# Fewer DMAs for building the stacked q/k operands and the max rows in the sync engine's attention pipeline

A Trainium2 kernel in raw Bass, reviewed for correctness before it was run.

## The reference

~~~python
import numpy as np
import jax
import jax.numpy as jnp
def _softmax(x, axis=-1):
    return jax.nn.softmax(x, axis=axis)
def _gelu(x):
    return jax.nn.gelu(x, approximate=True)
def _silu(x):
    return jax.nn.silu(x)
def _sigmoid(x):
    return jax.nn.sigmoid(x)
def _layernorm(x, axis=-1, eps=1e-05):
    m = jnp.mean(x, axis=axis, keepdims=True)
    v = jnp.var(x, axis=axis, keepdims=True)
    return (x - m) / jnp.sqrt(v + eps)
def _scatter_add(tgt, idx, src, axis=0):
    return tgt.at[idx].add(src)
def _segment_sum(src, seg, n):
    return jax.ops.segment_sum(src, seg, n)
kernel_name = 'mk_conv_attn_hybrid_d2_conv_nchw512_r4_289ad9'
def setup_inputs(seed: int=0):
    np.random.seed(seed)
    _w = jnp.asarray
    def _rec_inputs():
        import jax
        import jax.numpy as jnp
        _gk = jax.random.key(seed)
        x = -0.000125 + 0.9999 * jax.random.normal(jax.random.fold_in(_gk, 1), (16, 128, 16, 16), jnp.float32)
        return x
    x = _rec_inputs()
    def _L0_conv_setup():
        import jax, jax.numpy as jnp
        import numpy as np
        B, C, H, W = (16, 128, 16, 16)
        D = C // 8
        key = jax.random.key(seed)
        ks = jax.random.split(key, 8)
        s = 0.02
        x = jax.random.normal(ks[0], (B, C, H, W), dtype=jnp.float32)
        Wq = jax.random.normal(ks[1], (D, C), dtype=jnp.float32) * s
        bq = jnp.zeros((D,), dtype=jnp.float32)
        Wk = jax.random.normal(ks[2], (D, C), dtype=jnp.float32) * s
        bk = jnp.zeros((D,), dtype=jnp.float32)
        Wv = jax.random.normal(ks[3], (C, C), dtype=jnp.float32) * s
        bv = jnp.zeros((C,), dtype=jnp.float32)
        gamma = jnp.full((1,), 0.5, dtype=jnp.float32)
        return {'x': x, 'Wq': Wq, 'bq': bq, 'Wk': Wk, 'bk': bk, 'Wv': Wv, 'bv': bv, 'gamma': gamma}
    _L0_conv_all = _L0_conv_setup()
    _L0_conv_in = {k: v for k, v in _L0_conv_all.items() if k in ('Wq', 'bq', 'Wk', 'bk', 'Wv', 'bv', 'gamma')}
    del _L0_conv_all
    def _L1_attn_setup():
        import jax, jax.numpy as jnp
        import numpy as np
        HIDDEN = 128
        NUM_HEADS = 8
        HEAD_DIM = HIDDEN // NUM_HEADS
        SCALE = float(np.sqrt(HEAD_DIM))
        key = jax.random.key(seed)
        ks = jax.random.split(key, 5)
        B, S = (4, 512)
        x = jax.random.normal(ks[0], (B, S, HIDDEN), dtype=jnp.float32)
        w_std = 1.0 / np.sqrt(HIDDEN)
        Wq = jax.random.normal(ks[1], (HIDDEN, HIDDEN), dtype=jnp.float32) * w_std
        Wk = jax.random.normal(ks[2], (HIDDEN, HIDDEN), dtype=jnp.float32) * w_std
        Wv = jax.random.normal(ks[3], (HIDDEN, HIDDEN), dtype=jnp.float32) * w_std
        Wo = jax.random.normal(ks[4], (HIDDEN, HIDDEN), dtype=jnp.float32) * w_std
        return {'x': x, 'Wq': Wq, 'Wk': Wk, 'Wv': Wv, 'Wo': Wo}
    _L1_attn_all = _L1_attn_setup()
    _L1_attn_in = {k: v for k, v in _L1_attn_all.items() if k in ('Wq', 'Wk', 'Wv', 'Wo')}
    del _L1_attn_all
    def _L1_ffn_setup():
        import jax, jax.numpy as jnp
        import numpy as np
        B, S, D = (4, 512, 128)
        E, H, K = (8, 256, 2)
        def _moe_forward(x, router_w, router_b, w1, b1, wg, bg, wv, bv, w2, b2):
            b, s, d = x.shape
            xf = x.reshape(-1, d)
            T = xf.shape[0]
            scores = xf @ router_w + router_b
            probs = jax.nn.softmax(scores, axis=-1)
            topk_p, topk_i = jax.lax.top_k(probs, K)
            gates = jnp.zeros((T, E), xf.dtype).at[jnp.arange(T)[:, None], topk_i].set(topk_p)
            h = jnp.einsum('td,edh->teh', xf, w1) + b1[None]
            gated = jax.nn.silu(jnp.einsum('teh,ehf->tef', h, wg) + bg[None]) * (jnp.einsum('teh,ehf->tef', h, wv) + bv[None])
            y = jnp.einsum('tef,efd->ted', gated, w2) + b2[None]
            out = jnp.einsum('ted,te->td', y, gates)
            return out.reshape(b, s, d)
        key = jax.random.key(seed)
        ks = jax.random.split(key, 8)
        s_in = 0.02
        return {'x': jax.random.normal(ks[0], (B, S, D), jnp.float32), 'router_w': jax.random.normal(ks[1], (D, E), jnp.float32) * s_in, 'router_b': jnp.zeros((E,), jnp.float32), 'w1': jax.random.normal(ks[2], (E, D, H), jnp.float32) * s_in, 'b1': jnp.zeros((E, H), jnp.float32), 'wg': jax.random.normal(ks[3], (E, H, H), jnp.float32) * s_in, 'bg': jnp.zeros((E, H), jnp.float32), 'wv': jax.random.normal(ks[4], (E, H, H), jnp.float32) * s_in, 'bv': jnp.zeros((E, H), jnp.float32), 'w2': jax.random.normal(ks[5], (E, H, D), jnp.float32) * s_in, 'b2': jnp.zeros((E, D), jnp.float32)}
    _L1_ffn_all = _L1_ffn_setup()
    _L1_ffn_in = {k: v for k, v in _L1_ffn_all.items() if k in ('router_w', 'router_b', 'w1', 'b1', 'wg', 'bg', 'wv', 'bv', 'w2', 'b2')}
    del _L1_ffn_all
    return {'x': x, 'L0_conv_Wq': _L0_conv_in['Wq'], 'L0_conv_bq': _L0_conv_in['bq'], 'L0_conv_Wk': _L0_conv_in['Wk'], 'L0_conv_bk': _L0_conv_in['bk'], 'L0_conv_Wv': _L0_conv_in['Wv'], 'L0_conv_bv': _L0_conv_in['bv'], 'L0_conv_gamma': _L0_conv_in['gamma'], 'L1_attn_Wq': _L1_attn_in['Wq'], 'L1_attn_Wk': _L1_attn_in['Wk'], 'L1_attn_Wv': _L1_attn_in['Wv'], 'L1_attn_Wo': _L1_attn_in['Wo'], 'L1_ffn_router_w': _L1_ffn_in['router_w'], 'L1_ffn_router_b': _L1_ffn_in['router_b'], 'L1_ffn_w1': _L1_ffn_in['w1'], 'L1_ffn_b1': _L1_ffn_in['b1'], 'L1_ffn_wg': _L1_ffn_in['wg'], 'L1_ffn_bg': _L1_ffn_in['bg'], 'L1_ffn_wv': _L1_ffn_in['wv'], 'L1_ffn_bv': _L1_ffn_in['bv'], 'L1_ffn_w2': _L1_ffn_in['w2'], 'L1_ffn_b2': _L1_ffn_in['b2']}
def reference(x, L0_conv_Wq, L0_conv_bq, L0_conv_Wk, L0_conv_bk, L0_conv_Wv, L0_conv_bv, L0_conv_gamma, L1_attn_Wq, L1_attn_Wk, L1_attn_Wv, L1_attn_Wo, L1_ffn_router_w, L1_ffn_router_b, L1_ffn_w1, L1_ffn_b1, L1_ffn_wg, L1_ffn_bg, L1_ffn_wv, L1_ffn_bv, L1_ffn_w2, L1_ffn_b2):
    import jax
    import jax.numpy as jnp
    def _L0_conv_ref(x, Wq, bq, Wk, bk, Wv, bv, gamma):
        import jax, jax.numpy as jnp
        import numpy as np
        B, C, H, W = (16, 128, 16, 16)
        D = C // 8
        b, c, h, w = x.shape
        n = h * w
        xf = x.reshape(b, c, n)
        q = jnp.einsum('bcn,dc->bdn', xf, Wq) + bq[None, :, None]
        k = jnp.einsum('bcn,dc->bdn', xf, Wk) + bk[None, :, None]
        v = jnp.einsum('bcn,oc->bon', xf, Wv) + bv[None, :, None]
        vk = jnp.einsum('bcn,bdn->bcd', v, k)
        out = jnp.einsum('bcd,bdn->bcn', vk, q)
        out = out.reshape(b, c, h, w)
        return gamma * out + x
    def _L1_attn_ref(x, Wq, Wk, Wv, Wo):
        import jax, jax.numpy as jnp
        import numpy as np
        HIDDEN = 128
        NUM_HEADS = 8
        HEAD_DIM = HIDDEN // NUM_HEADS
        SCALE = float(np.sqrt(HEAD_DIM))
        B, S, D = x.shape
        H, Hd = (NUM_HEADS, HEAD_DIM)
        q = (x @ Wq.T).reshape(B, S, H, Hd).transpose(0, 2, 1, 3)
        k = (x @ Wk.T).reshape(B, S, H, Hd).transpose(0, 2, 1, 3)
        v = (x @ Wv.T).reshape(B, S, H, Hd).transpose(0, 2, 1, 3)
        attn = jnp.einsum('bhqd,bhkd->bhqk', q, k) / SCALE
        attn = jax.nn.softmax(attn, axis=-1)
        out = jnp.einsum('bhqk,bhkd->bhqd', attn, v)
        out = out.transpose(0, 2, 1, 3).reshape(B, S, D)
        return out @ Wo.T
    def _L1_ffn_ref(x, router_w, router_b, w1, b1, wg, bg, wv, bv, w2, b2):
        import jax, jax.numpy as jnp
        import numpy as np
        B, S, D = (4, 512, 128)
        E, H, K = (8, 256, 2)
        def _moe_forward(x, router_w, router_b, w1, b1, wg, bg, wv, bv, w2, b2):
            b, s, d = x.shape
            xf = x.reshape(-1, d)
            T = xf.shape[0]
            scores = xf @ router_w + router_b
            probs = jax.nn.softmax(scores, axis=-1)
            topk_p, topk_i = jax.lax.top_k(probs, K)
            gates = jnp.zeros((T, E), xf.dtype).at[jnp.arange(T)[:, None], topk_i].set(topk_p)
            h = jnp.einsum('td,edh->teh', xf, w1) + b1[None]
            gated = jax.nn.silu(jnp.einsum('teh,ehf->tef', h, wg) + bg[None]) * (jnp.einsum('teh,ehf->tef', h, wv) + bv[None])
            y = jnp.einsum('tef,efd->ted', gated, w2) + b2[None]
            out = jnp.einsum('ted,te->td', y, gates)
            return out.reshape(b, s, d)
        return _moe_forward(x, router_w, router_b, w1, b1, wg, bg, wv, bv, w2, b2)
    def _gn(v, G=32, eps=1e-05):
        B_, C_, H_, W_ = v.shape
        g = v.reshape(B_, G, C_ // G, H_, W_)
        m = jnp.mean(g, axis=(2, 3, 4), keepdims=True)
        s = jnp.var(g, axis=(2, 3, 4), keepdims=True)
        return ((g - m) / jnp.sqrt(s + eps)).reshape(v.shape)
    def _ln_c(v, eps=1e-06):
        m = jnp.mean(v, axis=1, keepdims=True)
        s = jnp.var(v, axis=1, keepdims=True)
        return (v - m) / jnp.sqrt(s + eps)
    def _ln_t(v, eps=1e-05):
        m = jnp.mean(v, axis=-1, keepdims=True)
        s = jnp.var(v, axis=-1, keepdims=True)
        return (v - m) / jnp.sqrt(s + eps)
    def _to_tokens(v):
        B_, C_, H_, W_ = v.shape
        return v.reshape(B_, C_, H_ * W_).transpose(0, 2, 1)
    def _from_tokens(t, like):
        B_, C_, H_, W_ = like.shape
        return t.transpose(0, 2, 1).reshape(B_, C_, H_, W_)
    x = x + _L0_conv_ref(_gn(x), L0_conv_Wq, L0_conv_bq, L0_conv_Wk, L0_conv_bk, L0_conv_Wv, L0_conv_bv, L0_conv_gamma)
    t = _to_tokens(x)
    t = t + _L1_attn_ref(_ln_t(t), L1_attn_Wq, L1_attn_Wk, L1_attn_Wv, L1_attn_Wo)
    t = t + _L1_ffn_ref(_ln_t(t), L1_ffn_router_w, L1_ffn_router_b, L1_ffn_w1, L1_ffn_b1, L1_ffn_wg, L1_ffn_bg, L1_ffn_wv, L1_ffn_bv, L1_ffn_w2, L1_ffn_b2)
    x = _from_tokens(t, x)
    return x
_drawn_inputs = setup_inputs
def setup_inputs(seed=0):
    import zlib
    import numpy as np
    out = dict(_drawn_inputs(seed))
    spreads = {'L0_conv_bq': (0.0, 0.1),
     'L0_conv_bk': (0.0, 0.1),
     'L0_conv_bv': (0.0, 0.1),
     'L1_ffn_router_b': (0.0, 0.8),
     'L1_ffn_b1': (0.0, 0.8),
     'L1_ffn_bg': (0.0, 0.8),
     'L1_ffn_bv': (0.0, 0.8),
     'L1_ffn_b2': (0.0, 2.0)}
    factors = {'L1_ffn_router_w': 7.192,
     'L1_ffn_w1': 8.0,
     'L1_ffn_wg': 8.0,
     'L1_ffn_wv': 8.0,
     'L1_ffn_w2': 8.0}
    for name, (base, spread) in spreads.items():
        noise = np.random.default_rng([zlib.crc32(name.encode()), seed]).standard_normal(out[name].shape)
        drawn = base * np.exp(spread * noise) if base else spread * noise
        out[name] = jnp.asarray(drawn.astype(out[name].dtype))
    for name, factor in factors.items():
        out[name] = (out[name] * factor).astype(out[name].dtype)
    return out
~~~

## The kernel before

This version passed the check below.

Parts that the change does not touch are left out, as marked.

~~~python
from contextlib import ExitStack
import concourse.bass as bass
import numpy as np
from concourse import mybir
F32 = mybir.dt.float32
F32R = mybir.dt.float32r
BF16 = mybir.dt.bfloat16
U32 = mybir.dt.uint32
I32 = mybir.dt.int32
ALU = mybir.AluOpType
ACT = mybir.ActivationFunctionType
AX = mybir.AxisListType
B = 16
C = 128
N = 256
P = 128
TPB = N // P
NT = B * TPB
TOK = B * N
KD = 16
H = 8
HD = 16
E = 8
TOP = 2
FF = 256
GN_EPS = 1e-5
LN_EPS = 1e-5
SCALE = 0.25
RING = 3
STACK = 6 * HD
QROWS = STACK + 3
LOADS = 6
PART = 32
ROW = C + 2
PAIR = 2 * P
SLOTS = TOK + PAIR
MAXT = TOK // PAIR
ST = 39
assert ST >= (TOP * TOK + E * (PAIR - 1)) // PAIR
LANES = 12
WORDS = -(-ST // 8)
ROUTE = 22
GN = ((0, 1), (1, 4), (4, 8), (8, B))
RAMP = 4
LAST_GROUP = RAMP + 1
EXPERT_AT = {2: 2, 3: 3, 4: 6, 5: 9, 6: 12, 7: 16}
SPARE = ST - TOP * TOK // PAIR
PADS = E + SPARE
FIRST_COLS = (("gavg", P), ("ident", P), ("wkv", C + KD), ("wq", KD), ("bkv", C + KD), ("bq", 1), ("gamma", 1))
LATER_COLS = (("lower", P), ("awq", C), ("awk", C), ("awv", C), ("awo", 2 * C), ("rw", E), ("rb", E),
              ("target", 2 * NT), ("prefer", E), ("first_slot", E), ("step", MAXT), ("upto", E * E),
              ("tile_no", ST), ("powers", 8))
N_FIRST = sum(n for _, n in FIRST_COLS)
N_COLS = N_FIRST + sum(n for _, n in LATER_COLS)
def need(eng, sem, items, per=1, cap=None):
    v = items * per
    if isinstance(v, int):
        if cap is not None:
            v = min(v, cap * per)
        if v <= 0:
            return
    eng.wait_ge(sem, v)
def done(eng, sem, images, per=1, extra=0):
    v = images * per + extra
    if isinstance(v, int):
        v = min(v, B * per)
        if v <= 0:
            return
    eng.wait_ge(sem, v)
def waits_after(eng, met, waits, most=None):
    values = []
    for _, items, *more in waits:
        per = more[0] if more else 1
        v = items * per + (more[1] if len(more) > 1 else 0)
        if not isinstance(v, int):
            eng.lower_val(v)
        elif most is not None:
            v = min(v, most * per)
        values.append(v)
# ... lines 80 to 85 left out
def need_after(eng, met, *waits):
    waits_after(eng, met, waits)
def part(t, a):
    return t[:, a:6 - a:5 - 2 * a, :]
def halves(t):
    return t[:].rearrange("p (a n) -> p a n", a=2)
def live(b):
    return not isinstance(b, int) or 0 <= b < B
def within(j):
    return not isinstance(j, int) or 0 <= j < ST
def pick(t, i, n=1):
    return t[:, bass.ds(i, n), :].rearrange("p a n -> p (a n)")
def front(b):
    return RAMP <= b < B
def steps(eng, step, last, first=RAMP - 1):
    for t in range(first, last):
        step(t, t % 2)
def expert_words(eng, packed):
    return [eng.value_load(packed[0:1, g:g + 1], min_val=0, max_val=E ** 8 - 1) for g in range(WORDS)]
def expert_of(eng, words, j):
    return eng.snap((words[j // 8] // E ** (j % 8)) % E)
def constants():
    row = np.arange(P)
    pad = np.zeros((PADS + 1, PAIR, ROW), np.float32)
    pad.view(np.uint32)[PADS] = 0x3F803F80
    pad.view(np.uint32)[:PADS, :, C + 1] = TOP * TOK + np.arange(PADS * PAIR).reshape(PADS, PAIR)
    tok = NT * row[:, None, None] + np.arange(NT)[None, None, :] + TOK * np.arange(TOP)[None, :, None]
    tables = {
        "gavg": np.kron(np.eye(P // 4), np.full((4, 4), 0.25)), "ident": np.eye(P),
# ... lines 115 to 120 left out
    tables["target"] = tok.reshape(P, -1).astype(np.uint32).view(np.float32)
    return tables, pad
def hybrid_block(nc, x, cols, w1_t, b1, wg, bg, wv, bv2, w2, b2, pad, out):
    ctx = ExitStack()
    with ctx:
        def sb(name, shape, dt=F32):
            return ctx.enter_context(nc.sbuf_tensor(name, shape, dt))
        def ps(name, shape, dt=F32):
            return ctx.enter_context(nc.psum_tensor(name, shape, dt))
        def sem(name):
            return ctx.enter_context(nc.semaphore(name))
        X = sb("X", [P, B, N])
        T = sb("T", [P, NT, C])
        A = sb("A", [P, E, 2 * FF])
# ... lines 135 to 170 left out
        mparts = [sb(f"mparts{p}", [P, 3, H * TPB], BF16) for p in range(2)]
        mrow = [sb(f"mrow{p}", [3 * H * TPB, P], BF16) for p in range(2)]
        oT = [sb(f"oT{p}", [P, 16, 32]) for p in range(2)]
        rden = [sb(f"rden{p}", [P, 16]) for p in range(2)]
# ... lines 175 to 217 left out
        table_b = sb("table_b", [P, ST], I32)
        qst = sb("qst", [P, RING, H * N], BF16)
        kst = sb("kst", [P, RING, H * N], BF16)
        vring = sb("vring", [P, RING, TPB * C])
        prob = sb("prob", [P, H, TPB, N])
        MX = [ps(f"MX{i}", [P, 2, N]) for i in range(2)]
        EX = [ps(f"EX{i}", [P, 2, N]) for i in range(2)]
        PV = ps("PV", [P, 2, N])
        W = [ps(f"W{i}", [P, 512]) for i in range(3)]
        scr = nc.dram_tensor("qk_parts", (B, 6, P, N), BF16, kind="Internal").ap()
        slots = nc.dram_tensor("slots", (E * SLOTS + SPARE * PAIR, ROW), F32, kind="Internal").ap()
        res = nc.dram_tensor("res", (TOP * TOK + PADS * PAIR, C), F32, kind="Internal").ap()
# ... lines 230 to 246 left out
        def pair_of_rows(t, flat):
            return t[:].rearrange(flat)[:, 0:2 * ROW].rearrange("p (k c) -> p k c", c=ROW)
        xt_more = sb("xt_more", [P, LANES - 6, 2, ROW])
        xt = ([pair_of_rows(t, "p k n -> p (k n)") for t in kvT] + [pair_of_rows(t, "p a r -> p (a r)") for t in oT]
# ... lines 251 to 277 left out
        fin = [t[:].rearrange("p r n -> p (r n)").bitcast(F32)[:, 0:B // 2 * N].rearrange("p (b n) -> p b n", n=N)
               for t in (qst, kst)]
        names = """one_ld x_ld0 x_ld1 x_ld2 x_ld3 warm_ok f_ld c_ld z_pool z_dve g_bn g_ag g_sq g_m2 g_mm g_all g_sqm g_var
            g_eps g_rstd g_shift idb_ok xn_ok xs_ok kv_mm kv_ok q_mm q_ok vk_mm vk_ok out_mm x1_ok
            t1_mm T_ok bn1 agg1 nm1_ok ve1_ok rs1_ok nb1_ok tn1_ok t2_mm xnT_ok qk_mm hi_ok rest_ok
            mid_ok lo_ok v_mm v_ok vaug_ok parts_st stack_ld mx_mm mx_ok mp0 mr0 mp1 mp2 mT_mm mT_ok
            mrow_ld ex_mm ex_ok pv_mm oT_ok rden_ok onrm_ok ao_ok wo_mm t2_ok bn2 agg2 nm2_ok ve2_ok
            rs2_ok nb2_ok tn2_ok t3_mm x2T_ok rt_mm lg_ok z_cum ones_ok w_ld fold_ld0 fold_ld1 fold_ld2 fold_ld3 fold_ld4 fold_ld5 fold_ld6 fold_ld7 bgv_ld bgvT_mm bgvT_ok
            fold_mm A_ok fbias_mm brow_ok browT_mm bias_ok route lexp_ok rank_mm copy_ok tag_ok gate_ok
            row_st0 row_st1 cend_ok cnt_mm cnt_ok tab tab_ok pad_st pad2_st slot_ld0 slot_ld1
            slot_ld2 slot_ld3 slot_ld4 slot_ld5 slot_ld6 slot_ld7 slot_ld8 slot_ld9 slot_ld10 slot_ld11 xT_mm xT_ok Ae_ok gate_mm val_mm sg_ok gT_ok
            y_mm yb_ok ys_ok b2_ld res_st0 res_st1 res_st2 res_st3 sum fin_mm fin_ok out_st
            y_ld0 y_ld1 y_ld2 y_ld3""".split()
        s = {n: sem(n) for n in names}
        def pad_slots(eng, experts, pad_ok):
            eng.wait_ge(s["cnt_ok"], 1)
            for e in experts:
                n_e = eng.value_load(cnt_i[0:1, e:e + 1], min_val=0, max_val=TOK)
                eng.dma_start(slots[bass.ds(n_e + e * SLOTS, PAIR), :], pad[e]).then_inc(s[pad_ok], 16)
        def rows_sent(eng, b, q):
            if not isinstance(b, int) or b >= 0:
                eng.wait_ge(s[f"row_st{q}"], TOP * TPB * ((b - q) * 8 + 16))
        block = ctx.enter_context(nc.Block())
        @block.sync
        def _(sp):
            def load_images(g):
                lo, hi = GN[g]
                sp.dma_start(X[:, lo:hi, :], x[lo:hi].rearrange("b c n -> c b n")).then_inc(s[f"x_ld{g}"], 16)
            def load_expert(e):
                if e >= 4:
                    sp.wait_ge(s["xn_ok"], 4 * (e - 3))
                    sp.wait_ge(s["xs_ok"], 4 * (e - 3))
                sp.dma_start(fold_1[e], w1_t[e].rearrange("(k f) d -> f k d", f=P)).then_inc(s[f"fold_ld{e}"], 16)
                for n, w in enumerate((wg, wv)):
                    sp.dma_start(fold_w[e][:, :, n * FF:(n + 1) * FF], w[e].rearrange("(k f) n -> f k n", f=P)
                                 ).then_inc(s[f"fold_ld{e}"], 16)
            for g in range(len(GN)):
                load_images(g)
            sp.dma_start(kst[STACK:QROWS, :, :].rearrange("p r n -> p (r n)").bitcast(F32),
                         pad[PADS].rearrange("p c -> (p c)")[0:(QROWS - STACK) * RING * H * N // 2].rearrange(
                             "(p n) -> p n", p=QROWS - STACK)).then_inc(s["one_ld"], 16)
            load_expert(0)
            load_expert(1)
            def step(t, p):
                b, q = t - 4, p
                if live(b):
                    ring = b % RING if isinstance(b, int) else sp.snap(b % RING)
                    done(sp, s["mT_ok"], b + 1)
                    for part in range(3):
                        d = qst[STACK + part:STACK + part + 1, bass.ds(ring, 1), :]
                        sp.dma_start(d.rearrange("p o (r t) -> p (o r) t", t=P),
                                     mrow[q][part * H * TPB:(part + 1) * H * TPB, :]
                                     ).then_inc(s["mrow_ld"], 16)
                b = t - 2
                if live(b):
                    ring = b % RING if isinstance(b, int) else sp.snap(b % RING)
                    done_after(sp, (s["x_ld0"], 16), (s["parts_st"], b + 1, 16),
                               (s["ex_mm"], b - RING + 1, H))
                    src = scr[bass.ds(b, 1)].rearrange("o a (d h) t -> (o a d) h t", h=H)
                    for dst, runs in ((qst, ((0, 3), (0, 2), (0, 1))), (kst, ((3, 6), (4, 6), (5, 6)))):
                        row = 0
                        for lo, hi in runs:
                            n = (hi - lo) * HD
                            sp.dma_start(dst[row:row + n, bass.ds(ring, 1), :].rearrange("p o (h t) -> p (o h) t", h=H),
                                         src[lo * HD:hi * HD]).then_inc(s["stack_ld"], 16)
                            row += n
                b, q = t - 1, 1 - p
                if live(b):
                    done(sp, s["hi_ok"], b + 1)
                    done(sp, s["mid_ok"], b + 1)
                    done(sp, s["lo_ok"], b + 1)
                    sp.dma_start(scr[bass.ds(b, 1)].rearrange("o a p t -> (o p) a t"),
                                 parts[q][:]).then_inc(s["parts_st"], 16)
                for e, at in EXPERT_AT.items():
                    if t == at:
                        load_expert(e)
                if t == RAMP + 1:
                    sp.dma_start(b1c[:], b1.rearrange("e f k -> f e k")).then_inc(s["bgv_ld"], 16)
                    for n, v in enumerate((bg, bv2)):
                        sp.dma_start(bgvr[2 * E * n:2 * E * (n + 1), :], v.rearrange("e (k f) -> (e k) f", f=P)
                                     ).then_inc(s["bgv_ld"], 16)
                if t == RAMP + 4:
                    sp.dma_start(b2s[:], b2.partition_broadcast(P)).then_inc(s["b2_ld"], 16)
                if t == RAMP + 6:
                    sp.dma_start(slots[E * SLOTS:, :].rearrange("(a r) c -> a (r c)", a=P),
                                 pad[E:PADS].rearrange("t p c -> (t p) c").rearrange("(a r) c -> a (r c)", a=P)
                                 ).then_inc(s["pad_st"], 16)
                if t == RAMP:
                    sp.dma_start(w2s[:], w2.rearrange("e (k f) c -> f e k c", f=P)).then_inc(s["w_ld"], 16)
            steps(sp, step, B + 5, 0)
            pad_slots(sp, range(E // 2), "pad_st")
            sp.wait_ge(s["vk_mm"], B)
            sp.wait_ge(s["pad_st"], 16 * (E // 2 + 1))
            sp.wait_ge(s["pad2_st"], 16 * (E // 2))
            for p in range(2):
                sp.wait_ge(s[f"row_st{p}"], 16 * 4 * B // 2)
            sp.wait_ge(s["tab_ok"], 2)
            sp.wait_ge(s["onrm_ok"], B)
            sp.wait_ge(s["ao_ok"], B)
            sp.wait_ge(s["fold_mm"], E)
            sp.wait_ge(s["fbias_mm"], E)
            for j in range(ST):
                if j >= LANES:
                    i = j - LANES
                    sp.wait_ge(s[f"res_st{i % 4}"], 32 * (i // 4 + 1))
                first = sp.value_load(table_b[0:1, j:j + 1], min_val=0, max_val=E * SLOTS + (SPARE - 1) * PAIR)
                sp.dma_start(xt[j % LANES], slots[bass.ds(first, PAIR), :].rearrange("(p k) c -> p k c", k=2)
                             ).then_inc(s[f"slot_ld{j % LANES}"], 16)
            for lane in range(4):
                sp.wait_ge(s[f"res_st{lane}"], 32 * len(range(lane, ST, 4)))
            sp.wait_ge(s["xs_ok"], B)
            sp.wait_ge(s["pv_mm"], 2 * B)
            for g in range(4):
# ... lines 391 to 401 left out
        def _(pool):
# ... lines 403 to 406 left out
            for p in range(2):
                pool.memset(vaug[p][:, :, :, HD:HD + 1], 1.0).then_inc(s["z_pool"], 1)
            def group_roots(lo, hi, again):
                pool.wait_ge(s["g_eps"], again + 1)
                pool.tensor_tensor(grstd[:, lo:hi], gvar[:, lo:hi], neg_half[:, lo:hi],
                                   ALU.pow).then_inc(s["g_rstd"], 1)
            group_roots(*GN[0], 0)
# ... lines 414 to 417 left out
            def scatter_rows(b, q, n):
                done_after(pool, met, (s["route"], b + 1, ROUTE), (s["copy_ok"], b + 1),
                           (s["tag_ok"], b + 1), (s["gate_ok"], b + 1))
                for k in range(TPB):
                    pool.indirect_dma_start(
                        out=slots, out_offset=bass.IndirectOffsetOnAxis(ap=dest[q][:, n, k:k + 1], axis=0),
                        in_=rows[q][:, n, k, :], in_offset=None).then_inc(s[f"row_st{q}"], 16)
            def lo_parts(b, q):
                done(pool, s["mid_ok"], b + 1)
                done(pool, s["parts_st"], b - 1, 16)
                pool.tensor_tensor(part(parts[q], 2), halves(rest[q]), part(parts[q], 1),
                                   ALU.subtract).then_inc(s["lo_ok"], 1)
            def root_of_t(b):
                root(b, b % 2, nm1, ve1, rs1, nb1, "nm1_ok", "ve1_ok", "rs1_ok", "nb1_ok", "tn1_ok")
            def step(t, p):
                o = 1 - p
                b, q = t - 5, o
                if live(b):
                    done(pool, s["rden_ok"], b + 1)
                    done(pool, s["ao_ok"], b - 1)
                    pool.tensor_tensor(onrm[q][:], oT[q][:],
                                       rden[q][:].rearrange("p (a o) -> p a o", o=1).broadcast_to([P, 16, 32]),
                                       ALU.mult).then_inc(s["onrm_ok"], 1)
                if live(t - 7):
# ... lines 442 to 483 left out
            for j in range(ST):
                for k in range(2):
                    pool.wait_ge(s["ys_ok"], 2 * j + k + 1)
                    pool.indirect_dma_start(
                        out=res, out_offset=bass.IndirectOffsetOnAxis(ap=target[j % LANES][:, k, :], axis=0),
                        in_=ys[j % 4][:, k, :], in_offset=None).then_inc(s[f"res_st{j % 4}"], 16)
        @block.scalar
        def _(act):
# ... lines 492 to 498 left out
            def norm_x(b, p):
# ... lines 500 to 502 left out
                done(act, s["q_mm"], b - 1)
                act.activation(xn[p][:], pick(X, b), ACT.Identity, scale=grstd[:, bass.ds(b, 1)],
                               bias=gshift[:, bass.ds(b, 1)]).then_inc(s["xn_ok"], 1)
            def norm_plus_x(b, p):
                done(act, s["x1_ok"], b - 1)
                act.activation(xs[p][:], pick(X, b), ACT.Identity, scale=grstd1[:, bass.ds(b, 1)],
                               bias=gshift[:, bass.ds(b, 1)]).then_inc(s["xs_ok"], 1)
            def layer_norm(b, q, rs, nb, tn, nb_ok, tn_ok, used):
                done_after(act, (s["c_ld"], 16), (s[nb_ok], b + 1), (s[used], b - 1))
# ... lines 512 to 531 left out
            def hi_parts(b, q):
                done(act, s["qk_mm"], b + 1)
                done(act, s["parts_st"], b - 1, 16)
                act.copy(part(parts[q], 0), halves(W[0])).then_inc(s["hi_ok"], 1)
            def mid_parts(b, q):
                done(act, s["rest_ok"], b + 1)
                act.copy(part(parts[q], 1), halves(rest[q])).then_inc(s["mid_ok"], 1)
            def values(b, bank):
                done(act, s["v_mm"], b + 1)
# ... lines 541 to 546 left out
            def step(t, p):
# ... lines 548 to 572 left out
                    norm_x(t + 1, o)
                    norm_plus_x(t + 1, o)
                b, q = t - 6, p
                if live(b):
                    done(act, s["tn2_ok"], b + 1, TPB)
                    act.copy(rows[q][:, 1, :, 0:C], rows[q][:, 0, :, 0:C]).then_inc(s["copy_ok"], 1)
                    act.copy(rows[q][:, :, :, C + 1].bitcast(U32), tgt[:, :, bass.ds(TPB * b, TPB)]).then_inc(s["tag_ok"], 1)
                if live(t - 1):
                    mid_parts(t - 1, o)
                b, q = t - 4, p
                if live(b):
                    done(act, s["v_ok"], b + 1)
                    done(act, s["pv_mm"], b - 1, 2)
                    act.copy(vaug[q][:, :, :, 0:HD].rearrange("p k h d -> p (k h) d"),
                             pick(vring, b % RING).rearrange("p (r d) -> p r d", d=HD)
                             ).then_inc(s["vaug_ok"], 1)
                if t == B + 3:
                    folded(0, 1)
                if live(t - 1):
                    values(t - 1, W[2][:, 0:N])
                b, q = t - 6, p
                if live(b):
                    done(act, s["route"], b, ROUTE, 1)
                    for k in range(TPB):
                        act.activation(lexp[q][:, k, :], lg[q][:, k, :], ACT.Exp,
                                       bias=lneg[q][:, k, :]).then_inc(s["lexp_ok"], 1)
                if e:
                    for h in range(3):
                        head_exp(t - 4, h)
                if front(t):
                    rows_of_t(t)
                if e:
                    head_exp(t - 4, 3)
                    head_exp(t - 4, 4)
                if e:
                    head_exp(t - 4, 5)
                if t >= RAMP and live(t + 1):
                    norm_x(t + 1, o)
                if e:
                    head_exp(t - 4, 6)
                if e:
                    head_exp(t - 4, 7)
                if t >= RAMP and live(t + 1):
                    norm_plus_x(t + 1, o)
                b, q = t - 3, o
                if live(b):
                    done(act, s["mT_mm"], b + 1)
                    done(act, s["mrow_ld"], b - 1, 48)
                    act.copy(mrow[q][:], W[2][0:3 * H * TPB, 0:P // 2].bitcast(BF16)).then_inc(s["mT_ok"], 1)
                if t == B + 4:
                    folded(4, 5)
                if t == B + 5:
                    folded(6, 7)
            act.wait_ge(s["f_ld"], 16)
            act.dma_start(cs[:, N_FIRST:], cols[:, N_FIRST:]).then_inc(s["c_ld"], 16)
            norm_x(0, 0)
            norm_plus_x(0, 0)
            spare_q, spare_v = EX[0][0:KD, 0, :], PV[:, 0, :]
            query(0, 0, spare_q)
            vk_columns(0, 0)
            rows_of_t(0)
            norm_x(1, 1)
            first_norm(0, 0)
            normed_columns(0, 0)
            query(1, 1, spare_q)
            vk_columns(1, 1)
            norm_plus_x(1, 1)
            hi_parts(0, 0)
            norm_x(2, 0)
            rows_of_t(1)
            mid_parts(0, 0)
            values(0, spare_v)
            norm_plus_x(2, 0)
            query(2, 0, spare_q)
            vk_columns(2, 0)
            norm_x(3, 1)
            rows_of_t(2)
            norm_plus_x(3, 1)
            first_norm(1, 1)
            query(3, 1, spare_q)
            normed_columns(1, 1)
            vk_columns(3, 1)
            hi_parts(1, 1)
            rows_of_t(3)
            mid_parts(1, 1)
            values(1, spare_v)
            steps(act, step, B + 6)
            pad_slots(act, range(E // 2, E), "pad2_st")
            act.wait_ge(s["tab_ok"], 2)
            words = expert_words(act, packed)
            act.wait_ge(s["lo_ok"], B)
            act.wait_ge(s["fold_mm"], E)
            act.wait_ge(s["fbias_mm"], E)
            act.wait_ge(s["bias_ok"], 2)
            for j in range(-2, ST + 1):
# ... lines 668 to 673 left out
                if within(i):
# ... lines 675 to 677 left out
                    for k in range(2):
                        act.activation(sg[q][:, k, :], gate_b[q][:, k, :], ACT.Silu,
                                       bias=bias[:, bass.ds(e, 1), k:k + 1].rearrange("p o n -> p (o n)")
                                       ).then_inc(s["sg_ok"], 1)
                i, q = j - 1, (j - 1) % 2
# ... lines 683 to 693 left out
        def _(dve):
            for z in (qz[0], qz[1], vkz[0], vkz[1]):
                dve.memset(z[:], 0.0).then_inc(s["z_dve"], 1)
            for z in (cum[1], mask[1]):
                dve.memset(z[:], 0.0).then_inc(s["z_cum"], 1)
            def channel_stats(lo, hi):
                for b in range(lo, hi):
                    for g in range(len(GN)):
                        if b == GN[g][0]:
                            dve.wait_ge(s[f"x_ld{g}"], 16)
                    dve.bn_stats(gstat[:, b, :], X[:, b, :]).then_inc(s["g_bn"], 1)
            def channel_moments(lo, hi, again):
                dve.wait_ge(s["g_bn"], hi)
                for b in range(lo, hi):
                    dve.bn_aggr(gagg[:, b, :], gstat[:, b, :]).then_inc(s["g_ag"], 1)
                dve.wait_ge(s["g_ag"], hi)
                v = slice(lo, hi)
                dve.tensor_tensor(gtmp[:, v], gagg[:, v, 0], gagg[:, v, 0], ALU.mult).then_inc(s["g_sq"], 1)
                dve.wait_ge(s["g_sq"], again + 1)
                dve.tensor_tensor(gagg[:, v, 1], gagg[:, v, 1], gtmp[:, v], ALU.add).then_inc(s["g_m2"], 1)
            def group_variance(lo, hi, again, means=None):
                v = slice(lo, hi)
                if means is None:
                    means = MX[0][:, 0, 2 * lo:2 * hi]
                dve.wait_ge(s["g_mm"], again + 1)
                dve.tensor_copy(gall[:, v, :].rearrange("p b k -> p (b k)"), means).then_inc(s["g_all"], 1)
# ... lines 720 to 724 left out
                dve.tensor_scalar(gvar[:, v], gvar[:, v], GN_EPS, None, ALU.add).then_inc(s["g_eps"], 1)
            def group_scales(lo, hi, again):
                v = slice(lo, hi)
                dve.wait_ge(s["g_rstd"], again + 1)
                dve.scalar_tensor_tensor(gshift[:, v], gall[:, v, 0], -1.0, grstd[:, v], ALU.mult,
# ... lines 730 to 738 left out
            def over(v, n):
                return v.broadcast_to([P, v.shape[1], n])
            def along(v, k):
                return v.rearrange("p (o n) -> p o n", o=1).broadcast_to([P, k, v.shape[1]])
            def router(b, q):
                n = [0]
# ... lines 745 to 825 left out
            def key_values(b, q):
                done(dve, s["kv_mm"], b + 1)
                done(dve, s["vk_mm"], b - 1)
                dve.tensor_tensor(kvT[q][:], W[1][:, 0:TPB * (C + KD)].rearrange("p (k n) -> p k n", k=TPB),
                                  bkv_b.rearrange("p (o n) -> p o n", o=1).broadcast_to([P, TPB, C + KD]),
                                  ALU.add).then_inc(s["kv_ok"], 1)
            def first_sum(b, q):
# ... lines 833 to 838 left out
            def remainder(b, q):
                done(dve, s["hi_ok"], b + 1)
                done(dve, s["lo_ok"], b - 1)
                dve.tensor_tensor(halves(rest[q]), halves(W[0]), part(parts[q], 0),
                                  ALU.subtract).then_inc(s["rest_ok"], 1)
            def bias_rows(i):
# ... lines 845 to 853 left out
            def step(t, p):
# ... lines 855 to 866 left out
                if live(b):
# ... lines 868 to 871 left out
                    done(dve, s["oT_ok"], b + 1)
                    dve.reciprocal(rden[q][:], oT[q][:, :, HD]).then_inc(s["rden_ok"], 1)
                if t == B + 3:
                    dve.wait_ge(s["bgvT_mm"], 1)
# ... lines 876 to 927 left out
                if t in (LAST_GROUP - 2, LAST_GROUP - 1):
                    lo, hi = GN[3]
                    channel_stats(*((lo, (lo + hi) // 2), ((lo + hi) // 2, hi))[t - LAST_GROUP + 2])
                if t == LAST_GROUP - 1:
                    channel_moments(*GN[3], 3)
# ... lines 933 to 970 left out
            dve.tensor_copy(cnt_i[:], cnt[:]).then_inc(s["cnt_ok"], 1)
            tab(dve.tensor_tensor(cmp_, cnt[:].rearrange("p (e o) -> p e o", o=1).broadcast_to([P, E, MAXT]),
                                  along(slot_step, E), ALU.is_gt))
            tab(dve.tensor_reduce(tiles_e[:], cmp_, AX.X, ALU.add))
            tab(dve.tensor_tensor(upto[:], along(tiles_e[:], E), upto_c.rearrange("p (a b) -> p a b", a=E),
                                  ALU.mult))
            tab(dve.tensor_reduce(ends[:], upto[:], AX.X, ALU.add))
            tab(dve.tensor_tensor(past, tile_no.rearrange("p (j o) -> p j o", o=1).broadcast_to([P, ST, E]),
                                  along(ends[:], ST), ALU.is_ge))
            tab(dve.tensor_reduce(te[:], past, AX.X, ALU.add))
# ... lines 981 to 997 left out
            for j in range(-2, ST + 1):
# ... lines 999 to 1003 left out
                if within(i):
                    e = expert_of(dve, words, i)
                    need(dve, s["y_mm"], i - 1)
                    dve.wait_ge(s["val_mm"], i + 1)
                    for k in range(2):
                        dve.wait_ge(s["sg_ok"], 2 * i + k + 1)
                        dve.scalar_tensor_tensor(gT[q][:, k, :], val_b[q][:, k, :],
                                                 bias[:, bass.ds(e, 1), 2 + k:3 + k].rearrange("p o n -> p (o n)"),
                                                 sg[q][:, k, :], ALU.add, ALU.mult).then_inc(s["gT_ok"], 1)
                i, q = j - 1, (j - 1) % 2
                if within(i):
                    e = expert_of(dve, words, i)
                    need(dve, s["ys_ok"], i - 1, 2)
                    dve.wait_ge(s["y_mm"], i + 1)
                    dve.tensor_tensor(yb[q][:], y_b[q], b2s[:, bass.ds(e, 1), :].broadcast_to([P, 2, C]),
                                      ALU.add).then_inc(s["yb_ok"], 1)
            for g in range(8):
                if g % 2 == 0:
                    dve.wait_ge(s[f"y_ld{g // 2}"], 32)
                v = slice(g * (NT // 8), (g + 1) * (NT // 8))
                dve.tensor_tensor(y0[:, v, :], y0[:, v, :], y1[:, v, :], ALU.add).then_inc(s["sum"], 1)
        @block.tensor
        def _(pe):
            def group_means(lo, hi, again, means=None):
                pe.wait_ge(s["g_m2"], again + 1)
                if means is None:
                    means = MX[0][:, 0, 2 * lo:2 * hi]
                pe.matmul(means, gavg, gagg[:, lo:hi, :].rearrange("p b k -> p (b k)"),
                          start=True, stop=True).then_inc(s["g_mm"], 1)
            pe.wait_ge(s["f_ld"], 16)
            group_means(*GN[0], 0)
            pe.wait_ge(s["z_dve"], 4)
            def stack(t, b, h, lo=0, n=N, rows=STACK):
                v = t[0:rows, bass.ds(b % RING, 1), h * N + lo:h * N + lo + n]
                return v.rearrange("p o n -> p (o n)")
            def max_scores(b, c):
                k, pair = c // 4, c % 4
                if c == 0:
                    done(pe, s["stack_ld"], b + 1, 16 * LOADS)
                done(pe, s["mx_ok"], b, H, c - 1)
                if b == 0 and c == 0:
                    pe.wait_ge(s["g_all"], 3)
                for u in range(2):
                    h = 2 * pair + u
                    mm = pe.matmul(MX[c % 2][:, u, :], stack(qst, b, h, k * P, P), stack(kst, b, h),
                                   start=True, stop=True)
                mm.then_inc(s["mx_mm"], 1)
            def exp_scores(b, h):
                if h == 0:
                    done(pe, s["mrow_ld"], b + 1, 48)
                done(pe, s["ex_ok"], b, H, h - 1)
                for k in range(TPB):
                    mm = pe.matmul(EX[h % 2][:, k, :], stack(kst, b, h, k * P, P, QROWS),
                                   stack(qst, b, h, rows=QROWS), start=True, stop=True)
                mm.then_inc(s["ex_mm"], 1)
            def weigh(b, q, g):
                if g == 0:
                    done(pe, s["vaug_ok"], b + 1)
                    done(pe, s["oT_ok"], b)
                done(pe, s["ex_ok"], b, H, 4 * g + 4)
                for k in range(TPB):
                    for j in range(4):
                        mm = pe.matmul(PV[32 * j:32 * j + 32, g, :], vaug[q][:, k, 4 * g + j, :],
                                       prob[:, 4 * g + j, k, :], start=(k == 0), stop=(k == TPB - 1))
                mm.then_inc(s["pv_mm"], 1)
            def key_values(b, q):
                done(pe, s["xn_ok"], b + 1)
                done(pe, s["x1_ok"], b)
                for k in range(TPB):
                    mm = pe.matmul(W[1][:, k * (C + KD):(k + 1) * (C + KD)], xn[q][:, k * P:(k + 1) * P],
                                   wkv, start=True, stop=True)
                mm.then_inc(s["kv_mm"], 1)
            def query(b, q, bank):
                if b < RAMP:
                    done(pe, s["q_ok"], b)
                pe.matmul(bank, wq, xn[q][:], start=True, stop=True).then_inc(s["q_mm"], 1)
            def value_by_key(b, q):
                done(pe, s["kv_ok"], b + 1)
                for k in range(TPB):
                    mm = pe.matmul(W[1][0:KD, 0:C], kvT[q][:, k, C:C + KD], kvT[q][:, k, 0:C],
                                   start=(k == 0), stop=(k == TPB - 1))
                mm.then_inc(s["vk_mm"], 1)
            def conv_output(b, q):
                done(pe, s["vk_ok"], b + 1)
                done(pe, s["q_ok"], b + 1)
                pe.matmul(W[1][:, 0:N], vkz[q][:], qz[q][:], start=True, stop=True).then_inc(s["out_mm"], 1)
            def rows_of_t(b, q):
                done(pe, s["x1_ok"], b + 1)
                if b < RAMP:
                    done(pe, s["T_ok"], b)
                for k in range(TPB):
                    mm = pe.transpose(W[2][:, k * P:(k + 1) * P], x1[q][:, k * P:(k + 1) * P], ident)
                mm.then_inc(s["t1_mm"], 1)
            def normed_columns(b, q):
                done(pe, s["tn1_ok"], b + 1, TPB)
                for k in range(TPB):
                    mm = pe.transpose(W[0][:, k * P:(k + 1) * P], tn1[q][:, k, :], ident)
# ... lines 1101 to 1127 left out
            def fold_bias(*experts):
                for e in experts:
# ... lines 1130 to 1132 left out
                    for k in range(FF // P):
                        for n in range(4):
                            mm = pe.matmul(EX[i][32 * n:32 * n + 32].rearrange("p a n -> p (a n)")[:, at:at + P],
                                           b1c[:, e, k:k + 1].broadcast_to([P, 32]),
                                           fold_w[e][:, k, n * P:(n + 1) * P],
                                           start=(k == 0), stop=(k == FF // P - 1))
# ... lines 1139 to 1308 left out
            for j in range(-2, ST + 1):
# ... lines 1310 to 1330 left out
                if within(i):
# ... lines 1332 to 1334 left out
                    for u in range(2):
                        for k in range(FF // P):
                            mm = pe.matmul(y_b[q][:, u, :], gT[q][:, k, u * P:(u + 1) * P],
                                           w2s[:, bass.ds(e, 1), k, :].rearrange("p o c -> p (o c)"),
                                           start=(k == 0), stop=(k == FF // P - 1))
                    mm.then_inc(s["y_mm"], 1)
# ... lines 1341 to 1353 left out
def kernel(**inputs):
# ... lines 1355 to 1358 left out
    def by_head(w):
        return w.T.reshape(C, H, HD).transpose(0, 2, 1).reshape(C, C)
    wo = np.zeros((4, 32, 2, C), np.float32)
    wo[:, 0:HD] = a["L1_attn_Wo"].T.reshape(2, 4, HD, C).transpose(1, 2, 0, 3)
    bq = np.zeros((P, 1), np.float32)
    bq[0:KD, 0] = a["L0_conv_bq"]
# ... lines 1365 to 1369 left out
    }
    cols = np.concatenate([np.broadcast_to(small[k], (P, n)) for k, n in FIRST_COLS + LATER_COLS], axis=1)
    arrays = {
        "x": a["x"].reshape(B, C, N), "cols": cols,
# ... lines 1374 to 1379 left out
    for name, v in arrays.items():
        arrays[name] = v = np.ascontiguousarray(v)
        aps[name] = nc.dram_tensor(f"in_{name}", v.shape, mybir.dt.from_np(v.dtype), kind="ExternalInput").ap()
    out = nc.dram_tensor("out_0_dram", (B, C, N), F32, kind="ExternalOutput").ap()
    hybrid_block(nc, out=out, **aps)
    r = _run(nc, [{f"in_{name}": v for name, v in arrays.items()}], core_ids=[0])
    return r.results[0]["out_0_dram"].reshape(B, C, 16, 16)
~~~

## The change

The sync engine builds, for each image, the 96-row bf16 stacks `qst` and `kst` from the six hi/mid/lo parts in `scr`, then adds the three rows of the negated max. This version issues fewer and larger transfers. The six part products are reordered so that repeated parts can be read with a zero-step broadcast, giving five stack loads in place of six, and one DMA moves all 48 rows of `mrow` into the three max rows. `LOADS` and the `mrow_ld` waits are scaled to match.

~~~diff
--- before.py
+++ after.py
@@ -28,9 +28,9 @@
 SCALE = 0.25
 RING = 3
 STACK = 6 * HD
 QROWS = STACK + 3
-LOADS = 6
+LOADS = 5
 PART = 32
 ROW = C + 2
 PAIR = 2 * P
 SLOTS = TOK + PAIR
@@ -322,26 +322,22 @@
                 b, q = t - 4, p
                 if live(b):
                     ring = b % RING if isinstance(b, int) else sp.snap(b % RING)
                     done(sp, s["mT_ok"], b + 1)
-                    for part in range(3):
-                        d = qst[STACK + part:STACK + part + 1, bass.ds(ring, 1), :]
-                        sp.dma_start(d.rearrange("p o (r t) -> p (o r) t", t=P),
-                                     mrow[q][part * H * TPB:(part + 1) * H * TPB, :]
-                                     ).then_inc(s["mrow_ld"], 16)
+                    sp.dma_start(qst[STACK:QROWS, ring, :].rearrange("a (r t) -> a r t", t=P), mrow[q][:]).then_inc(s["mrow_ld"], 16)
                 b = t - 2
                 if live(b):
                     ring = b % RING if isinstance(b, int) else sp.snap(b % RING)
                     done_after(sp, (s["x_ld0"], 16), (s["parts_st"], b + 1, 16),
                                (s["ex_mm"], b - RING + 1, H))
-                    src = scr[bass.ds(b, 1)].rearrange("o a (d h) t -> (o a d) h t", h=H)
-                    for dst, runs in ((qst, ((0, 3), (0, 2), (0, 1))), (kst, ((3, 6), (4, 6), (5, 6)))):
-                        row = 0
-                        for lo, hi in runs:
-                            n = (hi - lo) * HD
-                            sp.dma_start(dst[row:row + n, bass.ds(ring, 1), :].rearrange("p o (h t) -> p (o h) t", h=H),
-                                         src[lo * HD:hi * HD]).then_inc(s["stack_ld"], 16)
-                            row += n
+                    src = scr[b].rearrange("a (d h) t -> a d (h t)", h=H)
+                    half = 4 * HD
+                    def twice(v):
+                        return v.rearrange("(o a) d n -> o (a d) n", o=1).broadcast_to([2, v.shape[0] * HD, H * N])
+                    for dst, lo, hi, v in ((qst, 0, half, twice(src[0:2])), (qst, half, STACK, src[0:3:2]),
+                                           (kst, 0, half // 2, twice(src[4:5])), (kst, half // 2, half, twice(src[5:6])),
+                                           (kst, half, STACK, src[3:6:2])):
+                        sp.dma_start(dst[lo:hi, ring, :], v).then_inc(s["stack_ld"], 16)
                 b, q = t - 1, 1 - p
                 if live(b):
                     done(sp, s["hi_ok"], b + 1)
                     done(sp, s["mid_ok"], b + 1)
@@ -616,9 +612,9 @@
                     norm_plus_x(t + 1, o)
                 b, q = t - 3, o
                 if live(b):
                     done(act, s["mT_mm"], b + 1)
-                    done(act, s["mrow_ld"], b - 1, 48)
+                    done(act, s["mrow_ld"], b - 1, 16)
                     act.copy(mrow[q][:], W[2][0:3 * H * TPB, 0:P // 2].bitcast(BF16)).then_inc(s["mT_ok"], 1)
                 if t == B + 4:
                     folded(4, 5)
                 if t == B + 5:
@@ -1049,9 +1045,9 @@
                                    start=True, stop=True)
                 mm.then_inc(s["mx_mm"], 1)
             def exp_scores(b, h):
                 if h == 0:
-                    done(pe, s["mrow_ld"], b + 1, 48)
+                    done(pe, s["mrow_ld"], b + 1, 16)
                 done(pe, s["ex_ok"], b, H, h - 1)
                 for k in range(TPB):
                     mm = pe.matmul(EX[h % 2][:, k, :], stack(kst, b, h, k * P, P, QROWS),
                                    stack(qst, b, h, rows=QROWS), start=True, stop=True)
~~~

## The check

The check is the build for the chip, then a run in the instruction-level simulator with its race detector on. The run must end, and the outputs must be finite and agree with the reference within bounds. The ways it can end:

A. it passes
B. a data race: two accesses to the same memory (SBUF, PSUM or DRAM) that nothing orders, a PSUM bank conflict among them
C. a semaphore race: a wait that different increments can meet, or an increment or clear that is not ordered with a wait and can change what the wait sees
D. deadlock or hang: instructions wait on each other for ever, whether the build finds the cycle, the simulator stops, or the run times out
E. NaN or inf turns up in an output or on the way
F. wrong values: finite, but they differ from the reference by more than the check allows
G. a read of memory that was never written or still holds another tile's data, or an access out of bounds
H. the build refuses the kernel: no space, an operand or instruction that the hardware rules do not allow, or a check of the builder such as low-precision accumulation
I. the chip stops the program with an error

## The review, before the run

**Pairing of parts.** `part(t, a)` selects rows `a` and `5 - a`, so `scr` holds q hi, q mid, q lo, k lo, k mid, k hi at 0..5.
- The old stacks were q [0,1,2,0,1,0] against k [3,4,5,4,5,5].
- The new `qst` is `twice(src[0:2])` = [0,1,0,1], then `src[0:3:2]` = [0,2].
- The new `kst` is [4,4], [5,5], then `src[3:6:2]` = [3,5].
- The pairs are hi·mid, mid·mid, hi·hi, mid·hi, hi·lo, lo·hi: the same six products, each once.
- Only the summation order changes, which matters at fp32 rounding level. A flipped top-2 choice would need a near tie, so it is unlikely.

**Indices and strides.** `steps` is a Python `range` loop, so `b` and `ring` are ints, and `scr[b]` and `qst[..., ring, :]` drop a dimension.
- `a (d h) t -> a d (h t)` merges h (step 256) with t (256 elements), giving [6, 16, 2048].
- In `twice`, a steps 32768 = 16·2048, so (a d) merges. The broadcast is [1,32,2048] to [2,32,2048], or [1,16,2048] to [2,16,2048].
- Destination rows 0:64 and 64:96 (`qst`), and 0:32, 32:64 and 64:96 (`kst`), cover all 96 rows without overlap. Nothing is left unwritten.
- Rows 96:99 of `kst` still come from `one_ld`.

**Max rows.** `mrow` row `16*part + r` must land at `qst[96+part, r*128:...]`. In flat order [48,128] maps to [3,16,128] exactly so, as the three old DMAs did.

**Shapes: the least trusted place.** None of the six DMAs has equal shapes on its two sides: [64,2048] from [2,32,2048], [32,2048] from [2,16,2048], [3,16,128] from [48,128].
- The passing version already moved a [16,128] source into a [1,16,128] destination, so strict equality is not required. That case differs only by a unit dimension, so it is weaker evidence than wanted.
- Element counts agree everywhere: 131072, 65536 and 6144.
- Every pattern has at most three dimensions.
- The Trainium skill's DMA page says the engine count is the largest number up to 16 that divides both sides' slowest dimensions. So sides that are split differently are an expected form: k = 2 for the stacks and 3 for the max rows.
- The same page warns against SBUF patterns whose later dimensions step partitions. The change keeps the SBUF partitions whole in dim 0 and does the splitting on the DRAM side or in the free dimension.
- A builder that insists on equal non-unit dimensions, or that splits the SBUF partition dimension to balance the sides, would refuse this or misplace rows.

**Semaphore counts.** `stack_ld` gets 5·16 = 80 per image, and the wait is `16 * LOADS` = 80. `mrow_ld` gets 16 per image, and both visible waits (ScalarE before it refills `mrow[q]`, PE before `exp_scores`) go from 48 to 16. A leftover 48 in unseen code would hang, but the visible producer and consumers are complete.

**Increments in flight.** Successive images may share `stack_ld` while loads are outstanding. This was already so: same queue, same issue points, same 16 per DMA. The change adds no overlap and reduces it for `mrow_ld`.

**Reuse of ring slots.** The stack loads still wait on `(s["ex_mm"], b - RING + 1, H)` before overwriting a slot. The max-row DMA for `b` is issued two steps later on the same sequencer, so it inherits that wait. `mrow[q]` is refilled only after `done(act, s["mrow_ld"], b - 1, 16)`, which covers image b − 2, the last user of that buffer.

**DRAM ordering.** The read of `scr[b]` still follows `(s["parts_st"], b + 1, 16)`. Overlapping source reads are harmless, and no destination element is named twice.

**Dtypes and names.** All sides are bf16, so there is no cast on a hardware queue. `half`, `twice`, `v`, `lo` and `hi` are local to `step`, and nothing later reads a clobbered value. PSUM is untouched.

The remaining doubt is the builder's view of the unequal shapes. The passing precedent and the consistent avoidance of split SBUF partitions point towards acceptance.

A 0.73, B 0.03, C 0.03, D 0.02, E 0.01, F 0.04, G 0.01, H 0.12, I 0.01

Forecast: A.

## The result

The version failed with a semaphore race.

~~~text
SemaphoreRace: SP (I-83) increments semaphore 152:stack_ld from 80 to 96 and is not ordered after PE (I-8153)'s wait for it >= 80, which can be met by SP (I-69) (incremented it to 16), SP (I-70) (incremented it to 32), SP (I-71) (incremented it to 48), SP (I-72) (incremented it to 64), SP (I-73) (incremented it to 80) and also by SP (I-70) (incremented it to 32), SP (I-71) (incremented it to 48), SP (I-72) (incremented it to 64), SP (I-73) (incremented it to 80) and this update: on hardware the wait may pass after either.
~~~

## The repair

A later version passed the same check. Against the failing version:

~~~diff
--- before.py
+++ after.py
@@ -274,19 +274,19 @@
             PV[:].rearrange("p a n -> p (a n)"), W[0][:], W[1][:], W[2][:]]
         gate_b = [t[:] for t in EX]
         val_b = [PV[:], W[0][:].rearrange("p (a n) -> p a n", a=2)]
         y_b = [W[1 + p][:, 0:2 * C].rearrange("p (k c) -> p k c", c=C) for p in range(2)]
         fin = [t[:].rearrange("p r n -> p (r n)").bitcast(F32)[:, 0:B // 2 * N].rearrange("p (b n) -> p b n", n=N)
                for t in (qst, kst)]
         names = """one_ld x_ld0 x_ld1 x_ld2 x_ld3 warm_ok f_ld c_ld z_pool z_dve g_bn g_ag g_sq g_m2 g_mm g_all g_sqm g_var
             g_eps g_rstd g_shift idb_ok xn_ok xs_ok kv_mm kv_ok q_mm q_ok vk_mm vk_ok out_mm x1_ok
             t1_mm T_ok bn1 agg1 nm1_ok ve1_ok rs1_ok nb1_ok tn1_ok t2_mm xnT_ok qk_mm hi_ok rest_ok
-            mid_ok lo_ok v_mm v_ok vaug_ok parts_st stack_ld mx_mm mx_ok mp0 mr0 mp1 mp2 mT_mm mT_ok
+            mid_ok lo_ok v_mm v_ok vaug_ok parts_st stack_ld0 stack_ld1 mx_mm mx_ok mp0 mr0 mp1 mp2 mT_mm mT_ok
             mrow_ld ex_mm ex_ok pv_mm oT_ok rden_ok onrm_ok ao_ok wo_mm t2_ok bn2 agg2 nm2_ok ve2_ok
             rs2_ok nb2_ok tn2_ok t3_mm x2T_ok rt_mm lg_ok z_cum ones_ok w_ld fold_ld0 fold_ld1 fold_ld2 fold_ld3 fold_ld4 fold_ld5 fold_ld6 fold_ld7 bgv_ld bgvT_mm bgvT_ok
             fold_mm A_ok fbias_mm brow_ok browT_mm bias_ok route lexp_ok rank_mm copy_ok tag_ok gate_ok
             row_st0 row_st1 cend_ok cnt_mm cnt_ok tab tab_ok pad_st pad2_st slot_ld0 slot_ld1
             slot_ld2 slot_ld3 slot_ld4 slot_ld5 slot_ld6 slot_ld7 slot_ld8 slot_ld9 slot_ld10 slot_ld11 xT_mm xT_ok Ae_ok gate_mm val_mm sg_ok gT_ok
             y_mm yb_ok ys_ok b2_ld res_st0 res_st1 res_st2 res_st3 sum fin_mm fin_ok out_st
             y_ld0 y_ld1 y_ld2 y_ld3""".split()
         s = {n: sem(n) for n in names}
         def pad_slots(eng, experts, pad_ok):
@@ -330,19 +330,19 @@
                     done_after(sp, (s["x_ld0"], 16), (s["parts_st"], b + 1, 16),
                                (s["ex_mm"], b - RING + 1, H))
                     src = scr[b].rearrange("a (d h) t -> a d (h t)", h=H)
                     half = 4 * HD
                     def twice(v):
                         return v.rearrange("(o a) d n -> o (a d) n", o=1).broadcast_to([2, v.shape[0] * HD, H * N])
                     for dst, lo, hi, v in ((qst, 0, half, twice(src[0:2])), (qst, half, STACK, src[0:3:2]),
                                            (kst, 0, half // 2, twice(src[4:5])), (kst, half // 2, half, twice(src[5:6])),
                                            (kst, half, STACK, src[3:6:2])):
-                        sp.dma_start(dst[lo:hi, ring, :], v).then_inc(s["stack_ld"], 16)
+                        sp.dma_start(dst[lo:hi, ring, :], v).then_inc(s[f"stack_ld{b % 2}"], 16)
                 b, q = t - 1, 1 - p
                 if live(b):
                     done(sp, s["hi_ok"], b + 1)
                     done(sp, s["mid_ok"], b + 1)
                     done(sp, s["lo_ok"], b + 1)
                     sp.dma_start(scr[bass.ds(b, 1)].rearrange("o a p t -> (o p) a t"),
                                  parts[q][:]).then_inc(s["parts_st"], 16)
                 for e, at in EXPERT_AT.items():
                     if t == at:
@@ -1029,19 +1029,19 @@
             pe.wait_ge(s["f_ld"], 16)
             group_means(*GN[0], 0)
             pe.wait_ge(s["z_dve"], 4)
             def stack(t, b, h, lo=0, n=N, rows=STACK):
                 v = t[0:rows, bass.ds(b % RING, 1), h * N + lo:h * N + lo + n]
                 return v.rearrange("p o n -> p (o n)")
             def max_scores(b, c):
                 k, pair = c // 4, c % 4
                 if c == 0:
-                    done(pe, s["stack_ld"], b + 1, 16 * LOADS)
+                    pe.wait_ge(s[f"stack_ld{b % 2}"], 16 * LOADS * (b // 2 + 1))
                 done(pe, s["mx_ok"], b, H, c - 1)
                 if b == 0 and c == 0:
                     pe.wait_ge(s["g_all"], 3)
                 for u in range(2):
                     h = 2 * pair + u
                     mm = pe.matmul(MX[c % 2][:, u, :], stack(qst, b, h, k * P, P), stack(kst, b, h),
                                    start=True, stop=True)
                 mm.then_inc(s["mx_mm"], 1)
             def exp_scores(b, h):
~~~

## Why

**What the message names.** In the failing version every stack load of every image counts on one semaphore: `sp.dma_start(dst[lo:hi, ring, :], v).then_inc(s["stack_ld"], 16)`. Each image issues five loads. I-69 to I-73 raise the count to 16, 32, 48, 64 and 80, so they are image 0's loads. I-83 raises it from 80 to 96, so it is image 1's first load. The waiter is image 0's `done(pe, s["stack_ld"], b + 1, 16 * LOADS)`, which is 16 · 5 · 1 = 80.

The intended sum is all five loads of image 0. The other sum is I-70 to I-73 plus I-83, which is also 80 and lacks I-69. I-69 is the load of `qst` rows 0:64. If the wait passes on that sum, the score matmuls may read rows that have not landed.

**Why nothing orders I-83 after the wait.** Image 1's stack loads are issued at t = 3.
- The `mT_ok` wait above them belongs to image t − 4 = −1, so it is skipped.
- The `ex_mm` term is (1 − 3 + 1) · 8 = −8, which holds nothing back.
- `x_ld0` and `parts_st` concern other transfers, and the tool found no order through them.

In general, the `mT_ok` wait before image b + 1's loads is that of image b − 1, so for image 1's loads there is none to put them behind PE's wait for image 0.

**Why this change exposed it.** The version before also shared one `stack_ld`, with the same wait structure, and passed. For images 0 and 1 only the number and form of the stack loads differ.
- The old loads had 48, 32 and 16 rows outermost on both sides. By the engine rule in the Trainium skill's DMA page, each ran on 16 engines.
- The new sources are [2,32,2048] or [2,16,2048], so the same rule gives 2 engines if the instruction carries them in that form.

A later load on all 16 engines posts its last increment only after the earlier loads' data on each of them. With 2 engines, the page says the sequencer writes the other 14 counts at once. The counts written at once for image 0's five loads then come to 70, and image 1's first load makes 84, so these counts alone pass 80 and say nothing of the data.

That the checker follows this engine rule is an inference. The runs show only that the old form passed and the new form did not.

**The repair.** It declares `stack_ld0` and `stack_ld1`, counts each load on `stack_ld{b % 2}`, and waits for `16 * LOADS * (b // 2 + 1)`. All three edits belong together.

Image 1 can no longer fill image 0's count. The next load on the same semaphore is image b + 2's, issued at t = b + 4. There SP has just run `done(sp, s["mT_ok"], b + 1)` with that step's b = t − 4, which is the earlier image. ScalarE sends `mT_ok` only after `mT_mm` of that image. By the names, `mT_mm` carries maxima of the scores that PE computed behind its wait; part of this chain is left out, but the passing run agrees with it.

This cures the ambiguity and does not merely hide it: the target is now the full sum of all loads of that parity issued so far, and any later one comes after the wait. Replacing `done` by `pe.wait_ge` drops the cap at `B`, which has no effect for b from 0 to 15.

The reordered parts, the broadcast loads, `LOADS = 5` and the single `mrow_ld` transfer all remain in the passing version, so the check finds no fault in them.

## On a chip

Whether it would do harm on a chip is not settled; this kernel was not run on one. The Trainium skill's DMA page reports stale reads on trn2 when two in-flight DMAs share one semaphore, and says that a hardware-queue DMA on fewer than 16 engines has the rest of its 16 counts written at once. That would let PE's wait pass while rows of image 0 in `qst` or `kst` are still stale, if image 1's loads were issued while image 0's were in flight.

Against this, SP waits for image 1's `parts_st` before it issues image 1's loads, and it issues that 128-row store after image 0's loads. By the same page the store runs on all 16 engines and its increment on each lands after that engine's earlier writes, so image 0's rows would already be there. No wait on `stack_ld` states that order, and the check did not accept it.

## The review in hindsight

The review reached the right place and dismissed it: "Successive images may share `stack_ld` while loads are outstanding. This was already so: same queue, same issue points, same 16 per DMA. The change adds no overlap". It assumed, without checking, that sharing which had passed would stay acceptable when the transfers changed form.

It had already worked out the number that differs, "k = 2 for the stacks and 3 for the max rows", but used it only to argue that the shapes were legal. Set against the old 48, 32 and 16 outermost rows, all on 16 engines, that number says completion order may have changed: the counts written at once, 5 · 14 + 14 = 84, already meet the wait for 80.

Reading the waits above image 1's loads at t = 3 would also have shown that no `mT_ok` wait runs and that the `ex_mm` target is −8. The tool found nothing there that follows PE's wait.

The section on counts checked only that totals match, 80 against 80. It did not ask which increments can make up the total. The checks on part pairing, shapes and `mrow_ld` counts held: all of these survive unchanged in the passing version.

## What to carry to other kernels

When a change reshapes DMAs that count on a shared semaphore, recompute how many engines each one uses. A small outermost dimension, such as a broadcast of two copies, can drop it from 16 to 2 and remove a completion order the old form may have relied on. Keeping 16 engines does not make a shared count safe: early engines of a later DMA in flight can fill it too. For each wait, find the first later increment of that semaphore and name the wait that holds it back; matching totals are not enough. If nothing holds it back, give alternate trips their own semaphore, and check that reuse two trips later is ordered behind the consumer.
